# A change to a kernel

A Trainium2 kernel in raw Bass. Each change is traced through the code before it is run; then its result is given, and at the end why.

## The inputs

The reference program's inputs, by name, type and shape:

~~~text
x: float32 [32, 32, 512]
ctx_1024: float32 [32, 257, 512]
mask_1x1xSxS2_ik0: int32 [1, 1, 32, 257]
L0_xattn_Wq: float32 [512, 512]
L0_xattn_bq: float32 [512]
L0_xattn_Wk: float32 [512, 512]
L0_xattn_bk: float32 [512]
L0_xattn_Wv: float32 [512, 512]
L0_xattn_bv: float32 [512]
L0_xattn_Wo: float32 [512, 512]
L0_xattn_bo: float32 [512]
L0_attn_Wq: float32 [512, 512]
L0_attn_bq: float32 [512]
L0_attn_Wk: float32 [512, 512]
L0_attn_bk: float32 [512]
L0_attn_Wv: float32 [512, 512]
L0_attn_bv: float32 [512]
L0_ffn_W1: float32 [8, 512, 2048]
L0_ffn_W2: float32 [8, 2048, 512]
L0_ffn_Wg: float32 [512, 8]
L0_ffn_bg: float32 [8]
~~~

## The kernel

This version passes the check below. Parts that the changes do not touch are left out, as marked.

~~~python
from contextlib import ExitStack
from itertools import count
import concourse.bass as bass
from concourse import mybir
F32 = mybir.dt.float32
F16 = mybir.dt.float16
I32 = mybir.dt.int32
U32 = mybir.dt.uint32
ALU = mybir.AluOpType
ACT = mybir.ActivationFunctionType
AX_X = mybir.AxisListType.X
P = 128
B, S, D = 32, 32, 512
# ... lines 14 to 16 left out
KC = D // P
HC = P // DK
T = B * S
NT = T // P
# ... lines 21 to 28 left out
P_BLOCKS = 2 * KC * LM // P + 1
E, FF = 8, 2048
# ... lines 31 to 37 stand in the diff
EPS = 1e-5
SX = 2.0 ** 8
# ... lines 40 to 44 left out
S2 = 2.0 ** 7
SH = 2.0 ** 3
NEG = -1e30
ISD = 1.0 / (float(DK) ** 0.5)
def perceiver_block(nc, i, out):
    ctx = ExitStack()
    with ctx:
# ... lines 52 to 55 left out
        banks = [ctx.enter_context(nc.psum_tensor(f"bank{n}", [P, 512], F32)) for n in range(8)]
        BA, BB, BC, BD, BE, BF, BG, BH = banks
# ... lines 58 to 64 left out
        H_BANKS = (BA, BB, BE, BF)
# ... lines 66 to 71 left out
        def view(off, shape, dt, parts=P):
# ... lines 73 to 85 left out
            def take(self, shape, dt, parts=P):
                v = view(self.at, shape, dt, parts)
                self.at += -(-size(shape, dt) // 32) * 32
                assert self.at <= self.end, (self.at, self.end)
                return v
        keep = Region(0, 28 * KB)
# ... lines 92 to 113 left out
        perm = keep.take([NT, CAP], F16)
        slot_iota = keep.take([CAP], F32)
# ... lines 116 to 118 left out
        wg_hl = [keep.take([KC, E], F16) for _ in range(2)]
        bg_bc = keep.take([E], F32)
        rank_order = keep.take([E], F32)
        tok_ids = keep.take([NT, 2], F16)
        own_ids = keep.take([NT, E, 2], F16)
        own_rank = keep.take([NT], F32)
        id_offset = keep.take([2], F32)
        logits, is_max, score, slot_of = (keep.take([NT, E], F32) for _ in range(4))
# ... lines 127 to 132 stand in the diff
        quarter_offset = keep.take([2], F32)
        ab_stage = keep.take([2, 2, 4], F32)
        ab_sd = keep.take([2, 2, 4], F32)
        ab = [keep.take([2, 2, 4], F16) for _ in range(2)]
        xa = Region(28 * KB, 204 * KB)
        q_off = xa.at
        qT = [xa.take([KC, T], F16) for _ in range(2)]
        wk_off = xa.at
        wk = [xa.take([KC, D], F16) for _ in range(2)]
        wv = [xa.take([KC, D], F16) for _ in range(2)]
        wo_off = xa.at
        wo = [xa.take([KC, D], F16) for _ in range(2)]
        attT = [xa.take([KC, T], F16) for _ in range(2)]
# ... lines 146 to 197 left out
        dft = [fa.take([2, 2, NF], F16) for _ in range(2)]
        idft = fa.take([KC, NF], F32)
        wf_off = fa.at
        wf = [[fa.take([KC, D], F16) for _ in range(2)] for _ in range(3)]
        assert fa.at <= kT_off
        spec_off = fa.at
        spec = [[fa.take([KC, D], F32) for _ in range(2)] for _ in range(3)]
        after_spec = fa.at
        prod = view(dft_off, [2, D], F32)
        PW = KC * 512
        PIECE = 8 * KB
# ... lines 209 to 214 stand in the diff
            return k % 4 if is_first(n) else k
        def piece_landed(n, k):
            if is_first(n):
# ... lines 218 to 229 left out
        hid_hl = [ea.take([FC, CAP], F16) for _ in range(2)]
        hid_f = [ea.take([2, CAP], F32) for _ in range(4)]
        xs = ea.take([2, KC, CAP], F16)
        x_rows = [ea.take([2 * D], F16), ea.take([2 * D], F16, parts=CB)]
        y_rows = [ea.take([D], F32), ea.take([P], F32)]
        x2_rows = [ea.take([D], F32), ea.take([P], F32)]
# ... lines 236 to 242 left out
        products unbound irfft_ps x2_done chain_dve chain_pool pool_waits
# ... lines 244 to 263 left out
        def _(sp):
# ... lines 265 to 310 left out
            for m in range(STEPS):
# ... lines 312 to 314 left out
                if m == 1:
                    sp.wait_ge(s["q_lo"], 2 * KC)
                    load_mixing(1)
                    load_mixing(2)
# ... lines 319 to 325 stand in the diff
                    sp.wait_ge(s["w_lo"], 2 + n)
                    sp.wait_ge(s["wt_lo"], 6)
# ... lines 328 to 354 left out
            for k in range(PIECES):
                if k < 4:
                    sp.wait_ge(s["e_lo"], k + 5)
                if k == 4:
# ... lines 359 to 371 stand in the diff
                        expert_pieces(r * E + e, e)
        @block.gpsimd
        def _(pool):
            g = nc.gpsimd
            def power(n):
                ts = slice(LN_GROUPS[n][0], LN_GROUPS[n][-1] + 1)
# ... lines 378 to 395 left out
            def last_keys(m, b):
# ... lines 397 to 399 left out
                g.tensor_tensor(p_last_f[:, js], sm[:, js, LM], recip[:, js], ALU.mult).then_inc(s["last_f32"], 1)
# ... lines 401 to 482 left out
            def l2_lo(t):
                pool.wait_ge(s["l2_hi"], t + 1)
                g.tensor_tensor(l2_tile(1, t), l2_f[:, t, :], l2_tile(0, t), ALU.subtract).then_inc(s["l2_lo"], 1)
# ... lines 486 to 493 left out
            power(6)
            out_rows = (out.rearrange("b q d -> (b q) d"), out.rearrange("b q (j d) -> (b q j) d", d=P))
# ... lines 496 to 511 stand in the diff
            def expert(n, e):
# ... lines 513 to 524 stand in the diff
            def round_(r, first=False):
# ... lines 526 to 532 stand in the diff
            pool.wait_ge(s["l2_stored"], 64)
            round_(0, True)
# ... lines 535 to 545 stand in the diff
            def hi(dst, src, scale):
                return a.activation(dst, src, ACT.Copy, scale=scale)
            def weight_hi(dst, src, landed):
                act.wait_ge(s[landed], 16)
                hi(dst[0], src, SW).then_inc(s["w_hi"], 1)
            def tokens_hi(dst, base, half):
                for t in range(half * HT, (half + 1) * HT):
                    act.wait_ge(s["tr_ps"], base + t + 1)
                    hi(dst(0, t), TR_BANKS[t % 4][:].rearrange("p (c x) -> p c x", c=KC), SX
# ... lines 555 to 559 left out
            def v_first(t):
                act.wait_ge(s["proj_ps"], KC + t + 1)
                hi(v_hl[0][:, t, :], FIRST_PROJ[KC + t][:], 1.0 / SW).then_inc(s["proj_hi"], 1)
# ... lines 563 to 574 left out
            def p_hi(m, b):
                act.wait_ge(s["recip_done"], m * 2 + 1 + b)
                for j in range(b * KC, b * KC + KC):
                    hi(p_hl[0][b][:, j - b * KC, :], sm[:, j, 0:LM], recip[:, j:j + 1]).then_inc(s["p_hi"], 1)
            def first_step():
                for k in range(KC):
                    act.wait_ge(s[f"first_landed{k}"], 32)
                    hi(wk[0][:, k], wk_stage[:, k], SW).then_inc(s["first_hi"], 1)
                    hi(ctx_hl[0][0][:, k], ctx_stage[0][:, k], SX).then_inc(s["first_hi" if k < KC - 1 else "split_hi"], 1)
# ... lines 584 to 591 left out
                hi(ctxl[0], ctxl_stage, SX).then_inc(s["ctxl_split"], 1)
# ... lines 593 to 596 left out
                hi(ctx_hl[1][0], ctx_stage[1], SX).then_inc(s["split_hi"], 1)
# ... lines 598 to 600 left out
                hi(ab[0], ab_sd, SW).then_inc(s["ab_split"], 1)
# ... lines 602 to 606 left out
                hi(vlast[0], BC[:, 0:P], 1.0 / SW).then_inc(s["last_hi"], 1)
# ... lines 608 to 612 left out
                for rows in (B, 2 * B):
                    hi(vl_cur[rows:rows + 1].rearrange("p (b c) x -> p b c x", b=PB),
                       bv_stage[rows:rows + 1].unsqueeze(1).broadcast_to((1, PB, KC, P)), SX).then_inc(s["bv_hi"], 1)
# ... lines 616 to 624 left out
            def mixing_weights_hi(k, n):
# ... lines 626 to 628 left out
                hi(wt[k][n][0], (wt_a[k], wt_sum)[n], SW).then_inc(s["wt_hi"], 1)
# ... lines 630 to 633 left out
            def fold_hi(n):
                act.wait_ge(s["fold_ps"], n + 1)
                hi(wf[n // KC][0][:, n % KC, :], FOLD_BANKS[n % 4][:], SF / (SW * SW)).then_inc(s["fold_hi"], 1)
            def step(st, par, landed, cur=True, nxt=True, mixing=None):
# ... lines 638 to 646 left out
                def v_hi(t):
                    if cur:
                        act.wait_ge(s["proj_ps"], n0 + 5 + t)
                        hi(v_hl[0][:, t, :], proj_bank(KC + t)[:], 1.0 / SW).then_inc(s["proj_hi"], 1)
                    else:
                        fold_hi(8 + t)
                def attention_hi():
                    act.wait_ge(s["pv_ps"], st * 2)
                    hi(att_st[0], pv_rows, 1.0 / SP_).then_inc(s["pv_hi"], 1)
# ... lines 656 to 661 left out
                if nxt:
                    act.wait_ge(s[f"ctx_landed{1 - par}"], landed)
                    hi(ctx_hl[1 - par][0], ctx_stage[1 - par], SX).then_inc(s["split_hi"], 1)
# ... lines 665 to 668 left out
                if st - 2 in OUT_STEPS:
                    n = OUT_STEPS.index(st - 2)
                    act.wait_ge(s[f"wo_landed{n}"], 16)
                    hi(wo[0][:, 2 * n:2 * n + 2], wo_stage, SW).then_inc(s["w_hi"], 1)
# ... lines 673 to 693 left out
            hi(dft_bias, BG[:, 0:KC * 4].rearrange("p (c m) -> p c m", c=KC), 1.0 / (SW * SW)).then_inc(s["abias_done"], 1)
            def piece_hi(n, k):
                at = piece_stage(n, k)
                act.wait_ge(s[f"e_landed{at}"], piece_landed(n, k))
                hi(w_hl[k][0], e_stage[at], SG if k < 4 else S2).then_inc(s["e_hi"], 1)
            tokens_hi(ln1T_tile, NT, 0)
            act.wait_ge(s["abias_done"], 1)
            def l2_split(t):
# ... lines 702 to 705 left out
                hi(l2_tile(0, t), l2_f[:, t, :], 1.0).then_inc(s["l2_hi"], 1)
            def gate_transpose_out(t):
                act.wait_ge(s["lt_ps"], t + 1)
                a.activation(l2T[:, t].rearrange("p h c x -> p (h c x)"), (BG, BH)[t % 2][:].bitcast(F16), ACT.Copy
                             ).then_inc(s["lt_done"], 1)
            for n, (m, c, half) in enumerate(SPEC_ORDER):
# ... lines 712 to 714 left out
                a.activation(spec[m][half][:, c, :], (BC, BD)[n % 2][:], ACT.Identity,
                             bias=dft_bias[:, c, m:m + 1], scale=1.0 / (SX * SF)).then_inc(s["spec_done"], 1)
# ... lines 717 to 723 stand in the diff
                        l2_split(t)
            act.wait_ge(s["unbound"], 2)
# ... lines 726 to 737 left out
            gate_transpose_out(HT + 2)
            gate_transpose_out(HT + 3)
# ... lines 740 to 752 stand in the diff
                        piece_hi(n, PIECES - 2)
                    elif k == 2:
                        piece_hi(n, PIECES - 1)
                    elif nxt and k % 2 and k > 1:
                        piece_hi(n + 1, k // 2 - 1)
                if nxt:
                    piece_hi(n + 1, 3)
                    act.wait_ge(s["y_ps"], n * 2 + 1)
                    piece_hi(n + 1, 4)
# ... lines 762 to 769 stand in the diff
            with act.If(act.value_load(more_rounds[0:1, 0:1], min_val=0, max_val=1) > 0):
                with act.Fori(1, ROUNDS) as r:
                    act.wait_ge(s["y_ps"], r * (2 * E))
# ... lines 773 to 776 left out
        def _(dve):
            v = nc.vector
            chain = count(1)
            def lo(dst, src, scale, h):
                return v.scalar_tensor_tensor(dst, src, scale, h, ALU.mult, ALU.subtract)
            def variances(ts, scale=1.0):
                for t in ts:
                    last = v.bn_aggr(mean_var[:, t, :], stats[:, t, :])
                last.then_inc(s["chain_dve"], 1)
                dve.wait_ge(s["chain_dve"], next(chain))
                v.tensor_scalar(var_eps[:, ts[0]:ts[-1] + 1], mean_var[:, ts[0]:ts[-1] + 1, 1], EPS, scale, ALU.add,
                                ALU.mult).then_inc(s["ln_var"], 1)
            def normalise(n, dst):
                dve.wait_ge(s["ln_rstd"], n + 1)
                for t in LN_GROUPS[n]:
                    v.tensor_scalar(dst[:, t, :], x_tok[:, t, :], mean_var[:, t, 0:1], rstd[:, t:t + 1],
                                    ALU.subtract, ALU.mult).then_inc(s["ln_out"], 1)
# ... lines 794 to 801 left out
            def token_stats(half):
# ... lines 803 to 805 left out
                last.then_inc(s["chain_dve"], 1)
                dve.wait_ge(s["chain_dve"], next(chain))
# ... lines 808 to 815 left out
            def query_lo(n):
# ... lines 817 to 819 left out
                v.tensor_tensor(qT[1][:, c, cols], q_f[n % 2], qT[0][:, c, cols], ALU.subtract).then_inc(s["q_lo"], 1)
            def scores(st, j):
                bank = SCORE_BANKS[j % 4]
                dve.wait_ge(s["s_ps"], st * PAIRS + j + 1)
                v.scalar_tensor_tensor(sm[:, j, :], bank[:, 0:L], bank[:, L:L + 1], mask_bias,
                                       ALU.add, ALU.add).then_inc(s["s_free"], 1)
            def maxima(st, b):
                js = slice(b * KC, b * KC + KC)
                dve.wait_ge(s["s_free"], st * PAIRS + 4 + 4 * b)
                v.reduce_max(row_max[:, js], sm[:, js, :], AX_X).then_inc(s["s_max"], 1)
# ... lines 830 to 845 left out
            def first_step():
# ... lines 847 to 860 left out
                v.tensor_scalar(bq_scaled, bq_col, SX, None, ALU.mult).then_inc(s["bq_done"], 1)
                k_bias = [kT[n][:, :, :, L] for n in range(2)]
                bk_all = bk_col.unsqueeze(2).broadcast_to((P, KC, PB))
                v.tensor_scalar(k_bias[0], bk_all, SK, None, ALU.mult).then_inc(s["chain_dve"], 1)
                dve.wait_ge(s["chain_dve"], next(chain))
# ... lines 866 to 879 left out
                v.tensor_tensor(ab_sd[:, 1], ab_stage[:, 0], ab_stage[:, 1], ALU.subtract).then_inc(s["ab_split"], 1)
# ... lines 881 to 891 left out
                lo(vlast[1], BC[:, 0:P], 1.0 / SW, vlast[0]).then_inc(s["last_lo"], 1)
# ... lines 893 to 905 left out
                lo(own, bv_stage[rows].unsqueeze(1).broadcast_to((1, PB, KC, P)), SX, own).then_inc(s["bv_lo"], 1)
# ... lines 907 to 917 left out
            def add_bias(n):
                dve.wait_ge(s["bias_landed"], 16)
                v.tensor_tensor(x_tok[:, n], x_tok[:, n], bias_tile, ALU.add).then_inc(s["x_biased"], 1)
            def weight_sums(k):
                dve.wait_ge(s[f"wt_landed{k}"], 16)
                v.tensor_tensor(wt_sum, wt_a[k], wt_b[k], ALU.add).then_inc(s["wt_sums"], 1)
                dve.wait_ge(s["wt_sums"], 2 * k + 1)
                v.tensor_tensor(wt_b[k], wt_a[k], wt_b[k], ALU.subtract).then_inc(s["wt_sums"], 1)
            def weight_half_sums(k):
                dve.wait_ge(s["wt_sums"], 2 * k + 2)
                for n, (dst, z) in enumerate(((wt_a[k], wt_sum), (wt_sum, wt_b[k]))):
# ... lines 929 to 931 left out
                    v.tensor_tensor(dst[:, 1], z[:, 0], z[:, 1], ALU.subtract).then_inc(s["wt_halves"], 1)
# ... lines 933 to 1007 left out
            def x1(t):
                dve.wait_ge(s["wo_ps"], t + 1)
                v.scalar_tensor_tensor(x_tok[:, t, :], (BE, BF, BA, BB)[t % 4][:], 1.0 / (SX * SW), x_tok[:, t, :],
                                       ALU.mult, ALU.add).then_inc(s["x1_done"], 1)
# ... lines 1012 to 1016 left out
            last.then_inc(s["chain_dve"], 1)
            dve.wait_ge(s["chain_dve"], next(chain))
# ... lines 1019 to 1025 left out
            last.then_inc(s["chain_dve"], 1)
            dve.wait_ge(s["chain_dve"], next(chain))
            variances(LN_GROUPS[3])
            normalise(3, xhat1)
            def piece_lo(n, k):
                dve.wait_ge(s["e_hi"], n * 8 + k + 1)
                lo(w_hl[k][1], e_stage[piece_stage(n, k)], SG if k < 4 else S2, w_hl[k][0]).then_inc(s["e_lo"], 1)
            rr, ii, ri, ir = (bind_sums[:, n] for n in range(4))
            a1, a2, b2 = (lhs_bind[:, n] for n in range(3))
            def bind(half, parity):
# ... lines 1036 to 1040 left out
                v.tensor_tensor(prod, k_, v_, ALU.mult).then_inc(s["products"], 1)
                dve.wait_ge(s["products"], done + 1)
                v.reduce_sum(bind_sums[:, 0:2, parity, bs], by_batch, AX_X).then_inc(s["products"], 1)
                dve.wait_ge(s["products"], done + 2)
                v.tensor_tensor(prod[:, 0], k_[:, 0], v_[:, 1], ALU.mult)
                v.tensor_tensor(prod[:, 1], k_[:, 1], v_[:, 0], ALU.mult).then_inc(s["products"], 1)
                dve.wait_ge(s["products"], done + 3)
                v.reduce_sum(bind_sums[:, 2:4, parity, bs], by_batch, AX_X).then_inc(s["products"], 1)
# ... lines 1049 to 1053 left out
                if parity == 0:
                    last.then_inc(s["chain_dve"], 1)
                    dve.wait_ge(s["chain_dve"], next(chain))
# ... lines 1057 to 1060 left out
                last.then_inc(s["chain_dve"], 1)
                dve.wait_ge(s["chain_dve"], next(chain))
            def unbind(half, parity):
# ... lines 1064 to 1066 left out
                def part(m, r):
# ... lines 1068 to 1079 left out
            def x2(t):
# ... lines 1081 to 1084 left out
                v.tensor_tensor(both, both, even.unsqueeze(1).broadcast_to((P, 2, NF)), ALU.add
                                ).then_inc(s["chain_dve"], 1)
                dve.wait_ge(s["chain_dve"], next(chain))
                v.tensor_tensor(both[:, 0], both[:, 0], odd, ALU.add)
                v.tensor_tensor(both[:, 1], both[:, 1], odd, ALU.subtract).then_inc(s["x2_done"], 1)
                dve.wait_ge(s["x2_done"], t + 1)
                return v.bn_stats(stats[:, t, :], x_tok[:, t, :])
            def l2_lo(t):
                dve.wait_ge(s["l2_hi"], t + 1)
                v.tensor_tensor(l2_tile(1, t), l2_f[:, t, :], l2_tile(0, t), ALU.subtract).then_inc(s["l2_lo"], 1)
# ... lines 1095 to 1105 left out
            last.then_inc(s["chain_dve"], 1)
            dve.wait_ge(s["chain_dve"], next(chain))
# ... lines 1108 to 1114 left out
            for n, (t, u) in ((5, LN_GROUPS[5]), (6, LN_GROUPS[6])):
                x2(t)
                x2(u).then_inc(s["chain_dve"], 1)
                dve.wait_ge(s["chain_dve"], next(chain))
                variances((t, u), SX ** -2)
                if n == 5:
                    dve.wait_ge(s["ln_rstd"], n + 1)
                    v.scalar_tensor_tensor(shift[:, t:u + 1], mean_var[:, t:u + 1, 0], -1.0, rstd[:, t:u + 1],
                                           ALU.mult, ALU.mult).then_inc(s["l2_shift"], 1)
# ... lines 1124 to 1128 left out
            def by_tile(z):
                return z.unsqueeze(1).broadcast_to((P, NT, E))
            def by_expert(z):
                return z.unsqueeze(2).broadcast_to((P, NT, E))
            dve.wait_ge(s["logits_ps"], 1)
            v.scalar_tensor_tensor(
                logits, BC[:, 0:NT * E].rearrange("p (t e) -> p t e", e=E), 1.0 / (SX * SG), by_tile(bg_bc),
                ALU.mult, ALU.add).then_inc(s["chain_dve"], 1)
            dve.wait_ge(s["chain_dve"], next(chain))
            v.reduce_max(top, logits, AX_X).then_inc(s["chain_dve"], 1)
            dve.wait_ge(s["chain_dve"], next(chain))
            v.tensor_tensor(is_max, logits, by_expert(top), ALU.is_equal).then_inc(s["chain_dve"], 1)
            dve.wait_ge(s["chain_dve"], next(chain))
            v.tensor_tensor(score, is_max, by_tile(rank_order), ALU.mult).then_inc(s["chain_dve"], 1)
            dve.wait_ge(s["chain_dve"], next(chain))
            v.reduce_max(top2, score, AX_X).then_inc(s["chain_dve"], 1)
# ... lines 1145 to 1152 stand in the diff
            dve.wait_ge(s["chain_dve"], next(chain))
            v.reduce_max(own_rank, slot_of, AX_X).then_inc(s["chain_dve"], 1)
            dve.wait_ge(s["chain_dve"], next(chain))
            def slots(rank):
                for half in range(2):
                    ts = slice(half * HT, (half + 1) * HT)
                    v.tensor_tensor(perm[:, ts], slot_iota.unsqueeze(1).broadcast_to((P, HT, CAP)),
                                    rank[:, ts].unsqueeze(2).broadcast_to((P, HT, CAP)), ALU.is_equal
                                    ).then_inc(s["perm_done"], 1)
            def first_gathered(c):
                dve.wait_ge(s["first_ps"], c + 1)
                last = v.tensor_copy(xs[:, :, c, :], FIRST_BANKS[c][:, 0:2 * CAP].rearrange("p (z x) -> p z x", z=2))
# ... lines 1165 to 1174 stand in the diff
                                id_offset.unsqueeze(1).broadcast_to((P, E, 2)), ALU.add)
                v.tensor_tensor(ids[1], BH[0:CB, 2 * E:4 * E].rearrange("p (e n) -> p e n", n=2),
                                id_offset[0:CB].unsqueeze(1).broadcast_to((CB, E, 2)), ALU.add)
                v.scalar_tensor_tensor(quarter_ids, BH[:, 2 * E:4 * E].rearrange("p (e n) -> p e n", n=2), float(KC),
# ... lines 1179 to 1200 stand in the diff
                    elif k == 2:
                        piece_lo(n, PIECES - 1)
                    elif nxt and k == 3:
                        piece_lo(n + 1, 0)
                if nxt:
                    for k in range(1, 4):
                        piece_lo(n + 1, k)
                if nxt:
                    gathered(n + 1)
                    for k in range(4, PIECES - 2):
                        piece_lo(n + 1, k)
# ... lines 1212 to 1225 stand in the diff
                    take_ids(r)
                    for k in range(PIECES - 2):
# ... lines 1228 to 1243 stand in the diff
        def _(pe):
            m = nc.tensor
            def product(out_ap, pairs):
                pairs = list(pairs)
                for n, (w, x) in enumerate(pairs):
                    last = m.matmul(out_ap, w, x, start=(n == 0), stop=(n == len(pairs) - 1))
                return last
            def split_product(out_ap, w, x, wi, xi):
                return product(out_ap, [(u[wi(c)], z[xi(c)]) for c in range(KC) for u, z in hl_passes(w, x)])
# ... lines 1253 to 1259 left out
            def queries(ns):
                for n in ns:
                    half, c = divmod(n, KC)
                    pe.wait_ge(s["q_f32"], from_zero(n - 1))
                    split_product(Q_BANKS[n][:], wq, lnT,
                                  lambda k: (slice(None), k, slice(c * P, (c + 1) * P)),
                                  lambda k: (slice(None), k, slice(half * D, (half + 1) * D))).then_inc(s["q_ps"], 1)
# ... lines 1267 to 1435 left out
            def bias_spectra():
                pe.wait_ge(s["ab_split"], 3)
                pe.wait_ge(s["pv_free"], STEPS * PB)
                for c in range(KC):
                    parity, part = divmod(c, 2)
# ... lines 1441 to 1444 left out
            for t in range(NT):
# ... lines 1446 to 1450 left out
                split_product((BE, BF, BA, BB)[t % 4][:], attT, wo,
                              lambda k: (slice(None), k, slice(t * P, (t + 1) * P)),
                              lambda k: (slice(None), k, slice(None))).then_inc(s["wo_ps"], 1)
# ... lines 1454 to 1459 left out
            def spectra(ns):
                for n in ns:
                    mm, c, half = SPEC_ORDER[n]
                    pe.wait_ge(s["spec_done"], from_zero(n - 1))
                    split_product((BC, BD)[n % 2][:], wf[mm], ln1T[half],
                                  lambda k: (slice(None), k, slice(c * P, (c + 1) * P)),
                                  lambda k: (slice(None), k, slice(None))).then_inc(s["spec_ps"], 1)
# ... lines 1467 to 1526 left out
            product(BE[:, 0:E], [(ones16, onehot16[:, k, :]) for k in range(NT)]).then_inc(s["count_ps"], 1)
# ... lines 1528 to 1540 left out
            def slot_ids(r):
                pe.wait_ge(s["own_done"], 1)
                pe.wait_ge(s["perm_done"], 2 * r + 4)
                product(BH[:, 0:2 * E], [(perm[:, t, 0:P], own_ids[:, t].rearrange("p e n -> p (e n)"))
                                         for t in range(NT)])
                for j in range(KC):
                    last = product(BH[j * CB:(j + 1) * CB, 2 * E:4 * E],
# ... lines 1548 to 1555 stand in the diff
                            last = m.transpose(bank[:, c * CAP + lo_:c * CAP + hi_],
                                               x_rows[part][:, z * D + c * P:z * D + (c + 1) * P],
                                               ident16[0:hi_ - lo_, 0:hi_ - lo_])
                last.then_inc(s["xt_ps"], 1)
            def last_slots(cs):
                for c in cs:
                    w = [z.rearrange("p (f d) -> p f d", f=KC) for z in w_hl[4 + c]]
                    for g in range(KC):
                        f = c * KC + g
                        for u, z in ((0, 0), (1, 0), (0, 1)):
                            for j in range(KC):
                                last = m.matmul(BD[j * CB:(j + 1) * CB, 0:P], hid_hl[z][:, f, P:CAP],
                                                w[u][:, g, j * P:(j + 1) * P],
# ... lines 1569 to 1574 stand in the diff
                    pe.wait_ge(s["gelu_done"], from_zero(n * 8 + k - 3))
# ... lines 1576 to 1586 stand in the diff
                    pe.wait_ge(s["e_lo"], n * 8 + 5 + c)
                    w = [z.rearrange("p (f d) -> p f d", f=KC) for z in w_hl[4 + c]]
                    for g in range(KC):
                        f = c * KC + g
                        if f % 2 == 0:
                            pe.wait_ge(s["h_lo"], n * 8 + f // 2 + 1)
# ... lines 1593 to 1602 stand in the diff
                if first:
                    first_gather()
# ... lines 1605 to 1607 left out
                expert(r * E, first=first)
                if first:
                    for e in range(1, E - 1):
                        expert(e)
                else:
                    with pe.Fori(1, E - 1) as e:
                        expert(r * E + e)
# ... lines 1615 to 1630 left out
def host_constants():
# ... lines 1632 to 1642 left out
    hi = fs.astype(np.float16)
# ... lines 1644 to 1656 left out
    return {
# ... lines 1658 to 1660 left out
        "idft": chunks(inv[:, :NF].astype(np.float32)),
        "ident": np.eye(P, dtype=np.float32),
        "ident16": np.eye(P, dtype=np.float16),
        "own_head": np.tile(np.repeat(np.eye(2, dtype=np.float32), DK, 0), (2, 1)),
        "slot_iota": np.tile(np.arange(1, CAP + 1, dtype=np.float32), (P, 1)),
        "tri16": np.triu(np.ones((P, P), np.float16), 1),
        "ones16": np.ones((P, P), np.float16),
# ... lines 1668 to 1673 stand in the diff
def lay_out(x, ctx_1024, mask_1x1xSxS2_ik0, L0_xattn_Wq, L0_xattn_bq, L0_xattn_Wk, L0_xattn_bk, L0_xattn_Wv,
            L0_xattn_bv, L0_xattn_Wo, L0_xattn_bo, L0_attn_Wq, L0_attn_bq, L0_attn_Wk, L0_attn_bk, L0_attn_Wv,
# ... lines 1676 to 1688 left out
    last = c[:, LM].reshape(B, KC, P).transpose(2, 1, 0)
# ... lines 1690 to 1718 left out
~~~

## The check

Each version is built for the chip and then run in the instruction-level simulator with its race detector on. The run must end, and the outputs must be finite and agree with the reference within bounds. A version can fail by a data race, a semaphore race, a deadlock, NaN or inf, wrong values, a read of memory that it has not written, or a refusal by the build. The simulator fills memory that was never written with NaN and refuses most reads of bytes that still belong to an earlier tile.

## Change 1, to the kernel above

~~~diff
--- before.py
+++ after.py
@@ -31,7 +31,11 @@
 FC = FF // P
 CAP = 160
 CB = CAP - P
-ROUNDS = -(-T // CAP)
+CAPS = (160, 160, 160, 160, 136, 112, 136, 120)
+RANK_AT = (0, 1, 2, 3, 4, 7, 5, 6)
+PARTS = [2 if cap > P else 1 for cap in CAPS]
+LEAN = PARTS.count(1)
+ROUNDS = 1 - (min(CAPS) - T) // CAP
 PIECES = 8
 NF = D // 2
 HT = NT // 2
@@ -127,6 +131,14 @@
         onehot16 = keep.take([NT, E], F16)
         top, top2 = (keep.take([NT], F32) for _ in range(2))
         most = keep.take([1], F32)
+        order_key = keep.take([E], F32)
+        by_expert_consts = keep.take([4, E], F32)
+        key_offset, rank_at, expert_no, cap_of = (by_expert_consts[:, n] for n in range(4))
+        expert_rank, sorted_counts, order_f = (keep.take([E], F32) for _ in range(3))
+        order = keep.take([E], I32)
+        pair_table = keep.take([2, E, E], F32)
+        token_rank = keep.take([NT], F32)
+        at_position = keep.take([NT, E], F32)
         more_rounds = keep.take([1], I32)
         ids = [keep.take([E, 2], I32), keep.take([E, 2], I32, parts=CB)]
         quarter_ids = keep.take([E, 2], I32)
@@ -209,6 +221,14 @@
         e_stage = ([view((172 + 8 * n) * KB, [PW], F32) for n in range(4)]
                    + [view(q_off + n * PIECE, [PW], F32) for n in range(4)])
         assert q_off + 4 * PIECE <= wo_off
+        def caps_of(n):
+            return CAPS[n] if isinstance(n, int) else CAP
+        def parts_of(n):
+            return PARTS[n] if isinstance(n, int) else 2
+        def rows_before(n):
+            return 16 * sum(PARTS[:n]) if isinstance(n, int) else n * 32 - 16 * LEAN
+        def fat_before(n):
+            return sum(z == 2 for z in PARTS[:n]) if isinstance(n, int) else n - LEAN
         def is_first(n):
             return isinstance(n, int) and n == 0
         def piece_stage(n, k):
@@ -319,7 +339,8 @@
                     for src, dst in ((i["slot_iota"], slot_iota), (i["tri16"], tri16), (i["ones16"], ones16),
                                      (i["wg"], wg_stage), (i["bg"].partition_broadcast(P), bg_bc),
                                      (i["rank_order"], rank_order), (i["tok_ids"], tok_ids),
-                                     (i["id_offset"], id_offset), (i["quarter_offset"], quarter_offset)):
+                                     (i["id_offset"], id_offset), (i["quarter_offset"], quarter_offset),
+                                     (i["by_expert"], by_expert_consts)):
                         sp.dma_start(dst, src).then_inc(s["gate_landed"], 16)
                 if m in OUT_STEPS:
                     n = OUT_STEPS.index(m)
@@ -359,13 +380,14 @@
                     sp.wait_ge(s["l2_stored"], 64)
                     sp.wait_ge(s["xs_done"], 2)
                 load_piece(1, 1, k)
-            def expert_pieces(n, e):
+            def expert_pieces(n, at):
+                e = sp.value_load(order[0:1, bass.ds(at, 1)], min_val=0, max_val=E - 1)
                 for k in range(PIECES):
                     sp.wait_ge(s["e_lo"], n * PIECES + (k - 7))
                     load_piece(n, e, k)
+            sp.wait_ge(s["routed"], 1)
             with sp.Fori(2, E) as e:
                 expert_pieces(e, e)
-            sp.wait_ge(s["routed"], 1)
             with sp.If(sp.value_load(more_rounds[0:1, 0:1], min_val=0, max_val=1) > 0):
                 with sp.Fori(1, ROUNDS) as r:
                     with sp.Fori(0, E) as e:
@@ -496,16 +518,19 @@
             x2_dram_rows = (i["x2_dram"], i["x2_dram"].rearrange("t (j d) -> (t j) d", d=P))
             row_ids, row_counts = (ids[0], quarter_ids), (T, T * KC)
             def scatter(n, e):
-                for part in range(2):
-                    pool.wait_ge(s["y_out" if part else "y_head"], n + 1)
+                for part in range(parts_of(n)):
+                    if part == 0 and parts_of(n) == 2:
+                        pool.wait_ge(s["y_head"], fat_before(n) + 1)
+                    else:
+                        pool.wait_ge(s["y_out"], n + 1)
                     pool.sem_inc(s["pool_waits"], 1)
                     g.indirect_dma_start(out=out_rows[part], out_offset=bass.IndirectOffsetOnAxis(
                                              ap=row_ids[part][:, e, 1:2].bitcast(U32), axis=0),
                                          in_=y_rows[part], in_offset=None, bounds_check=row_counts[part] - 1,
                                          oob_is_err=False
                                          ).then_inc(s["scattered"], 16)
-            def gather_tokens(e):
-                for part in range(2):
+            def gather_tokens(n, e):
+                for part in range(parts_of(n)):
                     g.indirect_dma_start(out=x_rows[part], out_offset=None, in_=i["l2_dram"],
                                          in_offset=bass.IndirectOffsetOnAxis(ap=ids[part][:, e, 0:1].bitcast(U32), axis=0)
                                          ).then_inc(s["x_rows_landed"], 16)
@@ -513,12 +538,12 @@
                 if e + 1 < E:
                     pool.wait_ge(s["xt_ps"], n)
                     pool.sem_inc(s["pool_waits"], 1)
-                    gather_tokens(e + 1)
+                    gather_tokens(n + 1, e + 1)
                 if e > 0:
                     scatter(n - 1, e - 1)
                 else:
                     pool.wait_ge(s["x2_stored"], 16)
-                for part in range(2):
+                for part in range(parts_of(n)):
                     g.indirect_dma_start(out=x2_rows[part], out_offset=None, in_=x2_dram_rows[part],
                                          in_offset=bass.IndirectOffsetOnAxis(ap=row_ids[part][:, e, 0:1].bitcast(U32), axis=0)
                                          ).then_inc(s["rows_landed"], 16)
@@ -526,7 +551,7 @@
                 pool.wait_ge(s["ids_done"], r + 1)
                 pool.sem_inc(s["pool_waits"], 1)
                 if not first:
-                    gather_tokens(0)
+                    gather_tokens(r * E, 0)
                 for e in range(E):
                     expert(r * E + e, e)
                 scatter(r * E + (E - 1), E - 1)
@@ -535,11 +560,11 @@
             pool.wait_ge(s["routed"], 1)
             with pool.If(pool.value_load(more_rounds[0:1, 0:1], min_val=0, max_val=1) > 0):
                 with pool.Fori(1, ROUNDS) as r:
-                    pool.wait_ge(s["scattered"], r * (32 * E))
+                    pool.wait_ge(s["scattered"], rows_before(r * E))
                     pool.sem_inc(s["pool_waits"], 1)
                     round_(r)
-                pool.wait_ge(s["scattered"], 32 * E * ROUNDS)
-            pool.wait_ge(s["scattered"], 32 * E)
+                pool.wait_ge(s["scattered"], 32 * E * ROUNDS - 16 * LEAN)
+            pool.wait_ge(s["scattered"], rows_before(E))
         @block.scalar
         def _(act):
             a = nc.scalar
@@ -717,7 +742,7 @@
                 if n in EARLY_PIECES:
                     piece_hi(0, EARLY_PIECES.index(n))
                 if n == 18:
-                    act.wait_ge(s["gate_landed"], 16 * 9)
+                    act.wait_ge(s["gate_landed"], 16 * 10)
                     hi(wg_hl[0], wg_stage, SG).then_inc(s["wg_split"], 1)
                 if n == 20:
                     for t in range(HT):
@@ -740,13 +765,15 @@
             for k in range(4, PIECES - 2):
                 piece_hi(0, k)
             def expert(n, prev=True, nxt=True):
+                slots = slice(0, caps_of(n))
                 for k in range(FC // 2):
                     act.wait_ge(s["h_ps"], n * 8 + k + 1)
                     act.wait_ge(s["h_lo"], from_zero(n * 8 + k - 3))
-                    a.activation(hid_f[k % 4], H_BANKS[k % 4][:, 0:2 * CAP].rearrange("p (c x) -> p c x", c=2),
+                    a.activation(hid_f[k % 4][:, :, slots],
+                                 H_BANKS[k % 4][:, 0:2 * CAP].rearrange("p (c x) -> p c x", c=2)[:, :, slots],
                                  ACT.Gelu_apprx_tanh, scale=1.0 / (SX * SG)).then_inc(s["gelu_done"], 1)
                     act.wait_ge(s["gelu_done"], n * 8 + k + 1)
-                    hi(hid_hl[0][:, 2 * k:2 * k + 2, :], hid_f[k % 4], SH).then_inc(s["h_hi"], 1)
+                    hi(hid_hl[0][:, 2 * k:2 * k + 2, slots], hid_f[k % 4][:, :, slots], SH).then_inc(s["h_hi"], 1)
                     if k == 0:
                         if prev:
                             act.wait_ge(s["y_ps"], n * 2)
@@ -762,8 +789,12 @@
                     piece_hi(n + 1, 5)
             def experts(r):
                 expert(r * E, prev=False)
-                with act.Fori(1, E - 1) as e:
-                    expert(r * E + e)
+                if is_first(r):
+                    for e in range(1, E - 1):
+                        expert(e)
+                else:
+                    with act.Fori(1, E - 1) as e:
+                        expert(r * E + e)
                 expert(r * E + (E - 1), nxt=False)
             experts(0)
             act.wait_ge(s["routed"], 1)
@@ -1145,8 +1176,6 @@
             dve.wait_ge(s["chain_dve"], next(chain))
             v.tensor_tensor(onehot16, score, by_expert(top2), ALU.is_equal).then_inc(s["onehot_done"], 1)
             dve.wait_ge(s["onehot_done"], 1)
-            v.tensor_tensor(own_ids, onehot16.unsqueeze(3).broadcast_to((P, NT, E, 2)),
-                            tok_ids.unsqueeze(2).broadcast_to((P, NT, E, 2)), ALU.mult).then_inc(s["own_done"], 1)
             dve.wait_ge(s["rank_ps"], 1)
             v.scalar_tensor_tensor(slot_of, BD[:, 0:NT * E].rearrange("p (t e) -> p t e", e=E), 1.0, onehot16,
                                    ALU.add, ALU.mult).then_inc(s["chain_dve"], 1)
@@ -1165,10 +1194,39 @@
                 if c % 2:
                     last.then_inc(s["xs_done"], 1)
             def gathered(n):
+                slots = slice(0, caps_of(n))
                 dve.wait_ge(s["xt_ps"], n)
                 for z in range(2):
-                    v.tensor_copy(xs[:, z].rearrange("p c x -> p (c x)"),
-                                  (BG, BH)[z][:].bitcast(F16)[:, 0:KC * CAP]).then_inc(s["xs_done"], 1)
+                    v.tensor_copy(xs[:, z, :, slots],
+                                  (BG, BH)[z][:].bitcast(F16)[:, 0:KC * CAP].rearrange("p (c x) -> p c x", c=KC)[:, :, slots]
+                                  ).then_inc(s["xs_done"], 1)
+            def over_pairs(z):
+                return z.unsqueeze(1).broadcast_to((P, E, E))
+            def along_pairs(z):
+                return z.unsqueeze(2).broadcast_to((P, E, E))
+            def chained(op):
+                op.then_inc(s["chain_dve"], 1)
+                dve.wait_ge(s["chain_dve"], next(chain))
+            def expert_order():
+                dve.wait_ge(s["count_ps"], 1)
+                counts = BE[:, 0:E]
+                chained(v.scalar_tensor_tensor(order_key, counts, float(E), key_offset, ALU.mult, ALU.add))
+                chained(v.tensor_tensor(pair_table[:, 0], over_pairs(order_key), along_pairs(order_key), ALU.is_gt))
+                chained(v.reduce_sum(expert_rank, pair_table[:, 0], AX_X))
+                chained(v.tensor_tensor(score, onehot16, by_tile(expert_rank), ALU.mult))
+                chained(v.reduce_sum(token_rank, score, AX_X))
+                chained(v.tensor_tensor(at_position, by_tile(rank_at), by_expert(token_rank), ALU.is_equal))
+                v.tensor_tensor(own_ids, at_position.unsqueeze(3).broadcast_to((P, NT, E, 2)),
+                                tok_ids.unsqueeze(2).broadcast_to((P, NT, E, 2)), ALU.mult).then_inc(s["own_done"], 1)
+                chained(v.tensor_tensor(pair_table[:, 0], along_pairs(rank_at), over_pairs(expert_rank), ALU.is_equal))
+                v.tensor_tensor(pair_table[:, 1], pair_table[:, 0], over_pairs(expert_no), ALU.mult)
+                chained(v.tensor_tensor(pair_table[:, 0], pair_table[:, 0], over_pairs(counts), ALU.mult))
+                v.reduce_sum(order_f, pair_table[:, 1], AX_X)
+                chained(v.reduce_sum(sorted_counts, pair_table[:, 0], AX_X))
+                v.tensor_copy(order, order_f)
+                chained(v.tensor_tensor(sorted_counts, sorted_counts, cap_of, ALU.subtract))
+                chained(v.reduce_max(most, sorted_counts, AX_X))
+                v.tensor_scalar(more_rounds, most, 0.0, None, ALU.is_gt).then_inc(s["routed"], 1)
             def take_ids(r):
                 dve.wait_ge(s["ids_ps"], r + 1)
                 v.tensor_tensor(ids[0], BH[:, 0:2 * E].rearrange("p (e n) -> p e n", n=2),
@@ -1179,22 +1237,28 @@
                                        quarter_offset.unsqueeze(1).broadcast_to((P, E, 2)), ALU.mult, ALU.add
                                        ).then_inc(s["ids_done"], 1)
             def rows_out(n):
-                dve.wait_ge(s["rows_landed"], n * 32 + 32)
-                dve.wait_ge(s["y_main"], n + 1)
+                dve.wait_ge(s["rows_landed"], rows_before(n + 1))
+                if parts_of(n) == 1:
+                    dve.wait_ge(s["y_ps"], n * 2 + 2)
+                    v.scalar_tensor_tensor(y_rows[0], BC[:], 1.0 / (S2 * SH), x2_rows[0], ALU.mult, ALU.add
+                                           ).then_inc(s["y_out"], 1)
+                    return
+                dve.wait_ge(s["y_main"], fat_before(n) + 1)
                 v.scalar_tensor_tensor(y_rows[0], BC[:], 1.0 / (S2 * SH), x2_rows[0], ALU.mult, ALU.add
                                        ).then_inc(s["y_head"], 1)
                 dve.wait_ge(s["y_ps"], n * 2 + 2)
                 v.scalar_tensor_tensor(y_rows[1], BD[:, 0:P], 1.0 / (S2 * SH), x2_rows[1], ALU.mult, ALU.add
                                        ).then_inc(s["y_out"], 1)
             def expert(n, prev=True, nxt=True, first=False):
+                slots = slice(0, caps_of(n))
                 if prev:
                     rows_out(n - 1)
                 for k in range(FC // 2):
                     dve.wait_ge(s["h_hi"], n * 8 + k + 1)
-                    v.scalar_tensor_tensor(hid_hl[1][:, 2 * k:2 * k + 2, :], hid_f[k % 4], SH,
-                                           hid_hl[0][:, 2 * k:2 * k + 2, :], ALU.mult, ALU.subtract
+                    v.scalar_tensor_tensor(hid_hl[1][:, 2 * k:2 * k + 2, slots], hid_f[k % 4][:, :, slots], SH,
+                                           hid_hl[0][:, 2 * k:2 * k + 2, slots], ALU.mult, ALU.subtract
                                            ).then_inc(s["h_lo"], 1)
-                    if first and k == 2:
+                    if first and k == 3:
                         take_ids(0)
                     if k == 0:
                         piece_lo(n, PIECES - 2)
@@ -1212,14 +1276,11 @@
             def round_(r, first):
                 if first:
                     slots(slot_of[:, :, 0])
-                    dve.wait_ge(s["count_ps"], 1)
-                    v.reduce_max(most, BE[:, 0:E], AX_X).then_inc(s["chain_dve"], 1)
-                    dve.wait_ge(s["chain_dve"], next(chain))
-                    v.tensor_scalar(more_rounds, most, float(CAP), None, ALU.is_gt).then_inc(s["routed"], 1)
                     piece_lo(0, 4)
                     for c in range(KC):
                         first_gathered(c)
                     slots(own_rank)
+                    expert_order()
                     piece_lo(0, 5)
                 else:
                     slots(own_rank)
@@ -1228,16 +1289,23 @@
                         piece_lo(r * E, k)
                     gathered(r * E)
                 expert(r * E, prev=False, first=first)
-                with dve.Fori(1, E - 1) as e:
-                    expert(r * E + e)
+                if first:
+                    for e in range(1, E - 1):
+                        expert(e)
+                else:
+                    with dve.Fori(1, E - 1) as e:
+                        expert(r * E + e)
                 expert(r * E + (E - 1), nxt=False)
                 rows_out(r * E + (E - 1))
             round_(0, True)
             dve.wait_ge(s["routed"], 1)
             with dve.If(dve.value_load(more_rounds[0:1, 0:1], min_val=0, max_val=1) > 0):
+                chained(v.tensor_tensor(score, at_position, by_tile(cap_of), ALU.mult))
+                chained(v.reduce_sum(token_rank, score, AX_X))
+                chained(v.scalar_tensor_tensor(own_rank, own_rank, float(CAP), token_rank, ALU.add, ALU.subtract))
                 with dve.Fori(1, ROUNDS) as r:
                     v.tensor_scalar(own_rank, own_rank, -float(CAP), None, ALU.add).then_inc(s["ranks_moved"], 1)
-                    dve.wait_ge(s["scattered"], r * (32 * E))
+                    dve.wait_ge(s["scattered"], rows_before(r * E))
                     dve.wait_ge(s["ranks_moved"], r)
                     round_(r, False)
         @block.tensor
@@ -1548,8 +1616,8 @@
                                    [(perm[:, t, P:CAP], own_ids[:, t].rearrange("p e n -> p (e n)")) for t in range(NT)])
                 last.then_inc(s["ids_ps"], 1)
             def token_transposes(n):
-                pe.wait_ge(s["x_rows_landed"], n * 32)
-                for part, (lo_, hi_) in enumerate(((0, P), (P, CAP))):
+                pe.wait_ge(s["x_rows_landed"], rows_before(n + 1) - 16 * PARTS[0])
+                for part, (lo_, hi_) in enumerate(((0, P), (P, CAP))[:parts_of(n)]):
                     for z in range(2):
                         bank = (BG, BH)[z][:].bitcast(F16)
                         for c in range(KC):
@@ -1569,6 +1637,7 @@
                                                 start=(f == 0 and u + z == 0), stop=(f == FC - 1 and z == 1))
                 last.then_inc(s["y_ps"], 1)
             def expert(n, nxt=True, first=False):
+                cap, parts = caps_of(n), parts_of(n)
                 pe.wait_ge(s["xs_done"], n * 2 + 2)
                 for k in range(FC // 2):
                     pe.wait_ge(s["e_lo"], n * 8 + k // 2 + 1)
@@ -1576,11 +1645,11 @@
                     for f in range(2):
                         at = (2 * k + f) % 4 * P
                         w = [z.rearrange("p (c f) -> p c f", c=KC) for z in w_hl[k // 2]]
-                        last = product(H_BANKS[k % 4][:, f * CAP:(f + 1) * CAP],
-                                       [(w[u][:, c, at:at + P], xs[:, z, c, :]) for c in range(KC)
+                        last = product(H_BANKS[k % 4][:, f * CAP:f * CAP + cap],
+                                       [(w[u][:, c, at:at + P], xs[:, z, c, 0:cap]) for c in range(KC)
                                         for u, z in ((0, 0), (0, 1), (1, 0))])
                     last.then_inc(s["h_ps"], 1)
-                    if first and k == 1:
+                    if first and k == 2:
                         slot_ids(0)
                 pe.wait_ge(s["y_out"], n)
                 for c in range(KC):
@@ -1593,10 +1662,12 @@
                         for u, z in ((0, 0), (1, 0), (0, 1)):
                             last = m.matmul(BC[:], hid_hl[z][:, f, 0:P], w[u][:, g, :],
                                             start=(f == 0 and u + z == 0), stop=(f == FC - 1 and z == 1))
-                    if c == KC - 1:
+                    if c == KC - 1 and parts == 2:
                         last.then_inc(s["y_main"], 1)
-                    if c % 2:
+                    if c % 2 and parts == 2:
                         last_slots((c - 1, c))
+                    elif c % 2:
+                        last.then_inc(s["y_ps"], 1)
                     if nxt and c == (1 if first else 0):
                         token_transposes(n + 1)
             def round_(r, first=False):
@@ -1668,6 +1739,8 @@
         "rank_order": np.tile(np.arange(E, 0, -1, dtype=np.float32), (P, 1)),
         "tok_ids": np.stack([np.arange(T), np.arange(T) - 2 * T], 1).reshape(NT, P, 2).swapaxes(0, 1).astype(np.float16),
         "id_offset": np.tile(np.array([0, 2 * T], np.float32), (P, 1)),
+        "by_expert": np.tile(np.array([[E - e + (T * E * (2 - e) * 2 if e < 2 else 0) for e in range(E)],
+                                       RANK_AT, range(E), CAPS], np.float32), (P, 1, 1)),
         "quarter_offset": np.stack([np.arange(P) // CB, np.arange(P) // CB + 2 * T * KC], 1).astype(np.float32),
         "diag": np.tile(np.eye(PAIRS, dtype=np.float32), (LAST_ROWS // PAIRS, 1)),
     }
~~~

### Trace

1. Hunks in order.
- Constants: `CAPS`, `RANK_AT`, `PARTS`, `LEAN`, new `ROUNDS`.
- `keep` gains `order_key` to `at_position`.
- Helpers `caps_of`, `parts_of`, `rows_before`, `fat_before`.
- SP: a tenth gate DMA; `expert_pieces` reads `order`; `wait routed` moves above the first loop.
- Pool: `scatter`, `gather_tokens` and the x2 gathers follow `parts_of`; `scattered` totals change.
- ACT: gate count 10, sliced `hid_f`/`hid_hl`, round 0 unrolled.
- DVE: `own_ids` and `routed` move into `expert_order`; `gathered`, `rows_out` and `expert` are sliced; `take_ids(0)` moves from k 2 to k 3; a rank fix precedes the later rounds.
- PE: narrower products, `slot_ids(0)` moves from k 1 to k 2, lean experts increment `y_ps` directly.
- Host: `by_expert`.

2. Constants. The caps above 128 are at positions 0 to 4 and 6, so `PARTS` = 2,2,2,2,2,1,2,1, its sum is 14 and `LEAN` = 2. `rows_before(8)` = 224, and the symbolic form at n = 8 gives 256 − 32 = 224. `fat_before(8)` is 6 in both forms. `ROUNDS` = 1 − (−912 // 160) = 1 + 6 = 7, and 112 + 6·160 = 1072 covers T = 1024. These agree.

3. Gate constants. The list now has ten DMAs and ACT waits `16 * 10`. Is `by_expert_consts` landed before DVE reads it? ACT's wait precedes `wg_split`, and the logits use `wg_hl`, whose `logits_ps` DVE waits on. The path through the PE's wait on `wg_split` is in unprinted lines, but `bg_bc` and `rank_order` from the same group are read by DVE under it as well.

4. Ordering arithmetic. `key_offset` is 32776 for expert 0, 16391 for expert 1 and 8 − e for the others; counts·8 is at most 8192, so the keys are distinct, and experts 0 and 1 take ranks 0 and 1. `over_pairs(order_key) > along_pairs(order_key)` summed over the last axis gives the number of larger keys. The one-hot of `rank_at[i] == expert_rank[j]`, times `expert_no`, gives the expert at position i. Positions 0 and 1 stay experts 0 and 1, matching the fixed piece loads. The largest intermediate is about 41,000, exact in fp32.

5. Operand legality: `order_key` and the count product each have one PSUM input (`BE`) and one from SBUF. The PSUM page allows one PSUM tensor input per VectorE instruction. Closed.

6. SP reads `order` after `wait_ge(s["routed"], 1)`. DVE writes `order`, then runs two chained operations and the `tensor_scalar` that increments `routed`. The later chained waits put the copy behind them on a strict FIFO engine. Moving the wait earlier cannot starve DVE: `routed` is raised before DVE's `expert(0)`, and pieces for experts 0 and 1 are loaded before the loop. No cycle is seen.

7. Slots beyond a cap. At cap 136, `last_slots` reads `hid_hl[z][:, f, P:CAP]`, whose columns 136 to 159 hold an earlier expert's finite values. Can a token there get a wrong row? In round 0 it can be scattered with garbage if its count exceeds the cap, but then `most > 0`, so round 1 runs with `own_rank + 160 − cap − 160`, and the row is written again after `scattered` has reached 224. The final value is right.

8. Lean counting. For n = 5, `rows_out` waits `rows_landed >= rows_before(6)` = 176, and y_ps ≥ 12. The PE increments `y_ps` at c = 1 and c = 3 in the lean branch, two per expert as before. Pool's lean `scatter` waits `y_out >= 6`. For n = 6, `y_head` must reach `fat_before(6) + 1` = 6, the sixth fat expert. The counts hold.

9. `token_transposes(1)` waits `rows_before(2) - 16 * PARTS[0]` = 64 − 32 = 32, which is two gathers for expert 1, since expert 0 gathers by matmul. For n = 8 it is 256 − 32 = 224 less the 32, from `rows_before(9)` = 256: 224, and the gathers for n = 1 to 8 total 12·16 + 32 = 224. Closed.

10. `expert_order` reads `counts = BE[:, 0:E]`. `H_BANKS = (BA, BB, BE, BF)`, so `BE` is also expert 0's hidden bank for k = 2. What orders the read before that write? In the old code `reduce_max(most, BE[:, 0:E])` ran, with a completion wait on `chain_dve`, before `first_gathered`. `first_gathered` raises `xs_done`, and the PE waits `xs_done >= 2` before expert 0. That closed the old read.

11. In the new round 0 DVE runs `slots(slot_of...)`, `piece_lo(0, 4)`, `first_gathered(0..3)`, `slots(own_rank)`, then `expert_order()`. `first_gathered(1)` and `first_gathered(3)` bring `xs_done` to 2. From there the PE may enter `expert(0)` while DVE is still in `slots(own_rank)`.

12. The PE's waits by hand for expert 0.
- k = 0: `e_lo >= 1`, `gelu_done >= from_zero(-3)`; writes `BA`.
- k = 1: `e_lo >= 1`, `from_zero(-2)`; writes `BB`.
- k = 2: `e_lo >= 2`, `from_zero(-1)`; writes `BE`.

The definition of `from_zero` is unprinted, but a negative argument names no gelu to await. `e_lo >= 2` concerns pieces 0 and 1, which are split before `round_`, whose first branch splits only 4 and 5. None of these is raised after the counts are read.

13. Does `slot_ids(0)` close it? It waits `own_done >= 1` and `perm_done >= 4`, and `own_done` comes after the first read of `counts`. But the hunk moves it to `if first and k == 2`, after the k = 2 products and their `h_ps`. At its old place, k = 1, it would stand before the `BE` write; now it stands after. Even `own_done` would leave the second read, `pair_table[:, 0] * over_pairs(counts)`, which is issued after the `own_ids` instruction.

14. Could ACT or SP carry the order? The k = 2 products wait on nothing from them beyond the constants above. So PE writes to `BE[:, 0:CAP]` and DVE reads of `BE[:, 0:8]`, same bank, all quadrants, are unordered. The PSUM page states that a TensorE write and a VectorE read of one bank and quadrant at once is a collision, not arbitrated. If the write lands first, the counts are hidden activations too, and the order is wrong.

15. Timing is near. The PE has 48 matmuls of 160 columns before k = 2, a few microseconds; DVE has two 640-element compares and about ten small operations before its second read. Neither is held by the other.

16. A smaller doubt: `pair_table[:, 1]` reads `pair_table[:, 0]` and the next DVE instruction overwrites it with no wait. Both stream in order on one FIFO engine; the Trainium skill does not name this write-after-read case as a hazard, so it stays only a doubt.

17. Weighing: counts, caps, order and lean paths hold. The fault is the late read of `BE` against expert 0's k = 2 write, unordered on every schedule as semaphores go, and a race detector should report it. Wrong values come behind it. The forecast is a data race.

Verdict before the run: it fails with a data race (chance of passing: 8 in 100).

### Result

The version failed with a data race.

~~~text
PsumBankConflict: PSUM bank conflict (core 0): PE WRITE(bank4) and the earlier DVE READ(bank4) both use PSUM bank 4, partitions 0-31, and nothing orders them: the earlier instruction is DVE instruction #832 and engine PE is only synchronized with DVE instructions through #829.
Prior Instruction I-4727 : DVE TensorScalarPtr wait:S[count_ps]>=1 out=[dt.float32@arena_set+6592:[[52224, 128], [1, 8]]] in=[dt.float32@bank4_set:[[512, 128], [1, 8]], 8, dt.float32@arena_set+6600:[[52224, 128], [1, 8]]] op0=AluOpType.mult reverse0=False op1=AluOpType.add reverse1=False apply_transpose=False is_tensor_scalar_addr=False is_scalar_tensor_tensor=True is_tensor_tensor_scan=False negate_second_output=False  update:S[chain_dve]++1
Current Instruction I-7532 :  PE Matmult wait:S[gelu_done]>=0 out=[dt.float32@bank4_set:[[512, 128], [1, 160]]] in=[dt.float16@arena_set+75264:[[104448, 128], [1, 160]], dt.float16@arena_set+34816:[[104448, 128], [1, 128]]] start_tensor_calc=True stop_tensor_calc=False tile_size=(128, 128) tile_position=(0, 0) 
~~~

## Trying a fix

Steps 10 to 14 found it: DVE #832, the `order_key` read of `BE` (bank 4), is unordered with PE's k = 2 product, which knows DVE only through #829. Both `counts` reads need an SBUF copy completed before `first_gathered` raises `xs_done`; `sorted_counts` is free until its own reduction.

~~~diff
--- before.py
+++ after.py
@@ -1209,6 +1209,5 @@
                 dve.wait_ge(s["chain_dve"], next(chain))
             def expert_order():
-                dve.wait_ge(s["count_ps"], 1)
-                counts = BE[:, 0:E]
+                counts = sorted_counts
                 chained(v.scalar_tensor_tensor(order_key, counts, float(E), key_offset, ALU.mult, ALU.add))
                 chained(v.tensor_tensor(pair_table[:, 0], over_pairs(order_key), along_pairs(order_key), ALU.is_gt))
@@ -1277,4 +1276,6 @@
                 if first:
                     slots(slot_of[:, :, 0])
+                    dve.wait_ge(s["count_ps"], 1)
+                    chained(v.tensor_copy(sorted_counts, BE[:, 0:E]))
                     piece_lo(0, 4)
                     for c in range(KC):
~~~

The copy is waited for on `chain_dve` before `first_gathered` raises `xs_done`, so PE's wait for 2 orders the only `BE` read before expert 0. Both later reads use SBUF, and the product is complete before `reduce_sum` overwrites `sorted_counts`. No tile is added, and `next(chain)` stays in program order. The remaining risk is a second fault behind the bank conflict, such as the uneven gather and scatter counts or the in-place `pair_table` product; the recounted totals agree. Chance of passing: 82 in 100.

The patched version passed the check.

The check passed, so the feared second fault did not show; the version was not run on a chip. The patch cures the fault by completing the count read before `xs_done`, and keeps the late `expert_order()`. It costs one added copy, with its completion wait, ahead of the first gather. The forecast's "only `BE` read before expert 0" is false: `x1` reads `BE` too, earlier.

## Why change 1 failed

The deciding rule is the PSUM page's in the Trainium skill: a TensorE write and a VectorE read of one bank and quadrant need a semaphore between them. Before the change, `v.reduce_max(most, BE[:, 0:E], AX_X)` completed through `chain_dve` ahead of `first_gathered`, so `xs_done` covered it. A chip could be harmed: an overlap raises `PSUM_COLLISION` and corrupts reads, and a write landing first replaces the counts (not run).

The trace in hindsight. The forecast was right. Steps 10 to 14 decided it, and they hold. The message names the first counts read, the `order_key` instruction; step 13's second read is not named.

Step 1 is wrong in one small point: `rows_out` is not sliced, it gains a branch for the lean experts. Step 12 rested on unprinted lines for `from_zero` and for the early splits of pieces 0 and 1; the message settles the first. Step 3 rested on left-out lines for the path to `wg_split`. Step 16's doubt over `pair_table[:, 0]` stands unchanged in the patched version, so the checker accepts it, which settles nothing about the chip.

To carry over. When a change moves a PSUM read later on its engine, list every semaphore raised between the old place and the new one, and check whether any of them releases another engine's access to the same bank and quadrants, such as a TensorE write. Evacuating the value, with a completion wait before that release, restores the order.
